# Re-split of the adjacency columns between the TensorE and VectorE transpose paths, with whole-chunk pipelining in place of two-block units and a shared SBUF buffer for the D and T rings

A Trainium2 kernel in raw Bass, reviewed for correctness before it was run.

## The reference

~~~python
import numpy as np
import jax
import jax.numpy as jnp
def _softmax(x, axis=-1):
    return jax.nn.softmax(x, axis=axis)
def _gelu(x):
    return jax.nn.gelu(x, approximate=True)
def _silu(x):
    return jax.nn.silu(x)
def _sigmoid(x):
    return jax.nn.sigmoid(x)
def _layernorm(x, axis=-1, eps=1e-05):
    m = jnp.mean(x, axis=axis, keepdims=True)
    v = jnp.var(x, axis=axis, keepdims=True)
    return (x - m) / jnp.sqrt(v + eps)
def _scatter_add(tgt, idx, src, axis=0):
    return tgt.at[idx].add(src)
def _segment_sum(src, seg, n):
    return jax.ops.segment_sum(src, seg, n)
kernel_name = 'mk_adj_resnorm_d1_adj_r2_b730fe'
def setup_inputs(seed: int=0):
    np.random.seed(seed)
    _w = jnp.asarray
    def _rec_inputs():
        import jax
        import jax.numpy as jnp
        _gk = jax.random.key(seed)
        x = -0.001003 + 1 * jax.random.normal(jax.random.fold_in(_gk, 1), (8192, 128), jnp.float32)
        _w = (1.0 + jnp.arange(8192, dtype=jnp.float32)) ** (-0.5)
        _w = _w / _w.mean()
        _pij = jnp.clip(0.000488281 * _w[:, None] * _w[None, :], 0.0, 1.0)
        _a = jax.random.uniform(jax.random.fold_in(_gk, 2), (8192, 8192)) < _pij
        _af = _a.astype(jnp.float32)
        _af = _af * jax.random.uniform(jax.random.fold_in(_gk, 3), (8192, 8192), jnp.float32, 0.05, 0.999999)
        adj = _af
        return (x, adj)
    x, adj = _rec_inputs()
    def _L0_gnn_setup():
        import jax, jax.numpy as jnp
        import numpy as np
        N = 3072
        HID = 128
        T = 350
        DENSITY = 0.05
        key = jax.random.key(seed)
        k1, k2, k3, k4, k5, k6 = jax.random.split(key, 6)
        h = jax.random.normal(k1, (N, HID), dtype=jnp.float32)
        a = jax.random.uniform(k2, (N, N), dtype=jnp.float32)
        mask = jax.random.uniform(k3, (N, N)) < DENSITY
        adj = jnp.where(mask, a, 0.0)
        simlar = jax.random.normal(k4, (N, N), dtype=jnp.float32)
        s = 1.0 / np.sqrt(HID)
        W_proj = jax.random.uniform(k5, (HID, HID), minval=-s, maxval=s, dtype=jnp.float32)
        b_proj = jnp.zeros((HID,), dtype=jnp.float32)
        W_gcn = jax.random.uniform(k6, (HID, HID), minval=-s, maxval=s, dtype=jnp.float32)
        b_gcn = jnp.zeros((HID,), dtype=jnp.float32)
        return {'h': h, 'adj': adj, 'simlar': simlar, 'W_proj': W_proj, 'b_proj': b_proj, 'W_gcn': W_gcn, 'b_gcn': b_gcn}
    _L0_gnn_all = _L0_gnn_setup()
    _L0_gnn_in = {k: v for k, v in _L0_gnn_all.items() if k in ('W_proj', 'b_proj', 'W_gcn', 'b_gcn')}
    del _L0_gnn_all
    return {'x': x, 'adj': adj, 'L0_gnn_W_proj': _L0_gnn_in['W_proj'], 'L0_gnn_b_proj': _L0_gnn_in['b_proj'], 'L0_gnn_W_gcn': _L0_gnn_in['W_gcn'], 'L0_gnn_b_gcn': _L0_gnn_in['b_gcn']}
def reference(x, adj, L0_gnn_W_proj, L0_gnn_b_proj, L0_gnn_W_gcn, L0_gnn_b_gcn):
    import jax
    import jax.numpy as jnp
    def _L0_gnn_ref(h, adj, simlar, W_proj, b_proj, W_gcn, b_gcn):
        import jax, jax.numpy as jnp
        import numpy as np
        N = 3072
        HID = 128
        T = 350
        DENSITY = 0.05
        sim = jnp.tanh(adj * simlar)
        filt = sim * (adj > 0).astype(sim.dtype)
        vals, idx = jax.lax.top_k(filt, T)
        nnz = jnp.sum(filt != 0, axis=1)
        keep = jnp.arange(T)[None, :] < nnz[:, None]
        rows = jnp.arange(filt.shape[0])[:, None]
        new_adj = jnp.zeros_like(filt).at[rows, idx].set(jnp.where(keep, vals, 0.0))
        h2 = jnp.tanh(h @ W_proj + b_proj)
        feat = jax.nn.relu(new_adj @ (h2 @ W_gcn) + b_gcn)
        return feat
    x = _layernorm(x + _L0_gnn_ref(x, adj, adj, L0_gnn_W_proj, L0_gnn_b_proj, L0_gnn_W_gcn, L0_gnn_b_gcn), axis=-1)
    return x
_drawn_inputs = setup_inputs
def setup_inputs(seed=0):
    import zlib
    import numpy as np
    out = dict(_drawn_inputs(seed))
    spreads = {'L0_gnn_b_proj': (0.0, 0.1), 'L0_gnn_b_gcn': (0.0, 0.1)}
    factors = {}
    for name, (base, spread) in spreads.items():
        noise = np.random.default_rng([zlib.crc32(name.encode()), seed]).standard_normal(out[name].shape)
        drawn = base * np.exp(spread * noise) if base else spread * noise
        out[name] = jnp.asarray(drawn.astype(out[name].dtype))
    for name, factor in factors.items():
        out[name] = (out[name] * factor).astype(out[name].dtype)
    return out
~~~

## The kernel before

This version passed the check below.

~~~python
from contextlib import ExitStack
import concourse.bass as bass
import concourse.mybir as mybir
from concourse.alu_op_type import AluOpType as ALU
F32 = mybir.dt.float32
BF16 = mybir.dt.bfloat16
I32 = mybir.dt.int32
ACT = mybir.ActivationFunctionType
AX = mybir.AxisListType
TOP = 350
EPS = 1e-5
D = 128
GROUP = 512
TILES = GROUP // D
CHUNK = 2048
P_COLS = 768
D_COLS = CHUNK - P_COLS
QUARTER = D_COLS // 4
P_BLOCKS = P_COLS // D
D_BLOCKS = D_COLS // D
BLOCKS = P_BLOCKS + D_BLOCKS
UNIT = 2
UNITS = P_BLOCKS // UNIT
LAG = 2
P_RING, D_RING, T_RING, F_RING, U_RING = 4, 2, 2, 4, 3
D_SHARE = [(D_BLOCKS * u // UNITS, D_BLOCKS * (u + 1) // UNITS) for u in range(UNITS)]
STEP_BITS = 30
def build(nc, x, adj, w_proj, b_proj, w_gcn, b_gcn, eye, same_row, out):
    N = x.shape[0]
    GROUPS = N // GROUP
    PAIRS = GROUPS // 2
    CHUNKS = N // CHUNK
    PAIR_CHUNKS = 2 * CHUNKS
    PAIR_UNITS = PAIR_CHUNKS * UNITS
    ROW_TILES = N // D
    assert PAIR_CHUNKS % P_RING == 0 and PAIR_UNITS % F_RING == 0 and PAIR_UNITS % U_RING == 0 and PAIRS >= 2
    ctx = ExitStack()
    with ctx:
        def sb(name, shape, dt=F32):
            return ctx.enter_context(nc.sbuf_tensor(name, shape, dt))
        def sem(name):
            return ctx.enter_context(nc.semaphore(name))
        p_tiles = sb("p_tiles", [D, P_RING, TILES * P_COLS])
        d_tiles = sb("d_tiles", [D, D_RING, 16 * QUARTER])
        t_tiles = sb("t_tiles", [D, T_RING, D_BLOCKS * GROUP])
        f_tiles = sb("f_tiles", [D, F_RING, UNIT * GROUP])
        g_sb = sb("g_sb", [D, CHUNKS, BLOCKS, D])
        junk = sb("junk", [D, max(16 * QUARTER, TILES * P_COLS)], BF16)
        x_sb = sb("x_sb", [D, 2, GROUP])
        feat = sb("feat", [D, GROUP])
        y_sb = sb("y_sb", [D, 2, GROUP])
        o_sb = sb("o_sb", [D, 2, GROUP])
        eye_sb = sb("eye_sb", [D, D])
        same_sb = sb("same_sb", [D, D])
        wp_sb = sb("wp_sb", [D, D])
        wg_sb = sb("wg_sb", [D, D])
        bp_sb = sb("bp_sb", [D, 1])
        bg_sb = sb("bg_sb", [D, 1])
        stats = sb("stats", [D, TILES, 6])
        mean = sb("mean", [D, 2, TILES])
        diff = sb("diff", [D, TILES])
        m2 = sb("m2", [D, TILES])
        var_eps = sb("var_eps", [D, 2, TILES])
        centred = sb("centred", [D, GROUP])
        rstd = sb("rstd", [D, TILES])
        minus_half = sb("minus_half", [D, TILES])
        p_count = sb("p_count", [D, GROUPS * CHUNKS])
        d_count = sb("d_count", [D, GROUPS * CHUNKS])
        bound = sb("bound", [D, GROUPS * CHUNKS])
        bound_group = sb("bound_group", [D, GROUPS])
        bound_max = sb("bound_max", [D, 1])
        bound_all = sb("bound_all", [1, 1])
        over_i = sb("over_i", [1, 1], I32)
        x_all = g_sb
        h2_t = t_tiles[:, :, :].rearrange("p s n -> p (s n)")[:, 0:N]
        x_t = f_tiles
        acc = ctx.enter_context(nc.psum_tensor("acc", [D, 2, GROUP], F32))
        tp = ctx.enter_context(nc.psum_tensor("tp", [D, U_RING, UNIT, GROUP], F32))
        tp_bank = tp[:, :, :, :].rearrange("p s u n -> p (s u) n")
        consts_loaded = sem("consts_loaded")
        x_chunk_loaded = [sem(f"x_chunk_loaded{c}") for c in range(CHUNKS)]
        xt_ready = sem("xt_ready")
        xt_copied = sem("xt_copied")
        pre_ready = sem("pre_ready")
        h2_ready = sem("h2_ready")
        g_ready = sem("g_ready")
        g_copied = sem("g_copied")
        half_set = sem("half_set")
        p_loaded = [sem(f"p_loaded{s}") for s in range(P_RING)]
        d_loaded = [sem(f"d_loaded{s}") for s in range(D_RING)]
        x_loaded = [sem(f"x_loaded{s}") for s in range(2)]
        p_squared = sem("p_squared")
        d_squared = sem("d_squared")
        d_turned = sem("d_turned")
        d_filtered = sem("d_filtered")
        d_used = sem("d_used")
        p_counted = sem("p_counted")
        d_counted = sem("d_counted")
        unit_turned = sem("unit_turned")
        unit_filtered = sem("unit_filtered")
        unit_used = sem("unit_used")
        feat_ready = sem("feat_ready")
        feat_turned = sem("feat_turned")
        y_ready = sem("y_ready")
        stats_ready = sem("stats_ready")
        mv_ready = sem("mv_ready")
        norm_step = sem("norm_step")
        o_ready = sem("o_ready")
        o_stored = [sem(f"o_stored{s}") for s in range(2)]
        bound_mm = sem("bound_mm")
        bound_step = sem("bound_step")
        bound_turned = sem("bound_turned")
        flag_ready = sem("flag_ready")
        e_loaded = sem("e_loaded")
        e_squared = sem("e_squared")
        e_filtered = sem("e_filtered")
        e_step = sem("e_step")
        e_kept = sem("e_kept")
        e_turned = sem("e_turned")
        e_copied = sem("e_copied")
        e_acc = sem("e_acc")
        e_y = sem("e_y")
        e_mv = sem("e_mv")
        e_pool = sem("e_pool")
        e_out = sem("e_out")
        e_stored = sem("e_stored")
        block = ctx.enter_context(nc.Block())
        adj_rows = adj.rearrange("(g t p) n -> g p t n", p=D, t=TILES)
        adj_strips = adj.rearrange("(g i c) n -> g c i n", c=32, i=16)
        x_rows = x.rearrange("(g t p) d -> g p t d", p=D, t=TILES)
        out_rows = out.rearrange("(g t p) d -> g p t d", p=D, t=TILES)
        flat_p = p_tiles[:, :, :].rearrange("p s n -> p (s n)")
        flat_d = d_tiles[:, :, :].rearrange("p s n -> p (s n)")
        flat_t = t_tiles[:, :, :].rearrange("p s n -> p (s n)")
        e_a = flat_p[:, 0:N]
        e_f = flat_d[:, 0:N]
        e_b = flat_t[:, 0:N]
        EXACT_STEPS = 2 + 6 * STEP_BITS + 11
        thr_i = sb("thr_i", [D, 1], I32)
        cand_i = sb("cand_i", [D, 1], I32)
        bit_i = sb("bit_i", [D, 1], I32)
        ok_i = sb("ok_i", [D, 1], I32)
        cnt = sb("cnt", [D, 1])
        need = sb("need", [D, 1])
        def exact_rows(dve, V, moments):
            with dve.Fori(0, ROW_TILES) as t:
                base = t * EXACT_STEPS
                thr_f, cand_f = thr_i[:, :].bitcast(F32), cand_i[:, :].bitcast(F32)
                dve.wait_ge(e_loaded, 48 * t + 48)
                V.scalar_tensor_tensor(e_b, e_a, 0.0, e_a, ALU.max, ALU.mult).then_inc(e_squared, 1)
                dve.wait_ge(e_filtered, t + 1)
                V.memset(thr_i[:, :], 0).then_inc(e_step, 1)
                V.memset(bit_i[:, :], 1 << (STEP_BITS - 1)).then_inc(e_step, 1)
                with dve.Fori(0, STEP_BITS) as b:
                    at = base + 2 + 6 * b
                    dve.wait_ge(e_step, at)
                    V.tensor_tensor(cand_i[:, :], thr_i[:, :], bit_i[:, :], ALU.bitwise_or).then_inc(e_step, 1)
                    dve.wait_ge(e_step, at + 1)
                    V.tensor_scalar(e_f, e_a, cand_f, None, ALU.is_ge, ALU.add, accum_out=cnt[:, :]).then_inc(e_step, 1)
                    dve.wait_ge(e_step, at + 2)
                    V.tensor_scalar(ok_i[:, :], cnt[:, :], float(TOP), -1.0, ALU.is_ge, ALU.mult).then_inc(e_step, 1)
                    dve.wait_ge(e_step, at + 3)
                    V.tensor_tensor(ok_i[:, :], ok_i[:, :], bit_i[:, :], ALU.bitwise_and).then_inc(e_step, 1)
                    dve.wait_ge(e_step, at + 4)
                    V.tensor_tensor(thr_i[:, :], thr_i[:, :], ok_i[:, :], ALU.bitwise_or).then_inc(e_step, 1)
                    V.tensor_single_scalar(bit_i[:, :], bit_i[:, :], 1, ALU.logical_shift_right).then_inc(e_step, 1)
                at = base + 2 + 6 * STEP_BITS
                dve.wait_ge(e_step, at)
                V.tensor_scalar(e_f, e_a, thr_f, None, ALU.is_gt, ALU.add, accum_out=cnt[:, :]).then_inc(e_step, 1)
                dve.wait_ge(e_step, at + 1)
                V.tensor_scalar(need[:, :], cnt[:, :], -1.0, float(TOP), ALU.mult, ALU.add).then_inc(e_step, 1)
                V.tensor_scalar(e_f, e_a, thr_f, None, ALU.is_equal).then_inc(e_step, 1)
                dve.wait_ge(e_step, at + 3)
                V.tensor_tensor_scan(e_b, e_f, e_f, 0.0, ALU.add, ALU.max).then_inc(e_step, 1)
                dve.wait_ge(e_step, at + 4)
                V.scalar_tensor_tensor(e_f, e_b, need[:, :], e_f, ALU.is_le, ALU.mult).then_inc(e_step, 1)
                dve.wait_ge(e_step, at + 5)
                V.scalar_tensor_tensor(e_b, e_a, thr_f, e_f, ALU.is_gt, ALU.add).then_inc(e_step, 1)
                dve.wait_ge(e_step, at + 6)
                for c in range(CHUNKS):
                    lo, mid, hi = c * CHUNK, c * CHUNK + P_COLS, (c + 1) * CHUNK
                    V.tensor_tensor(e_f[:, lo:mid], e_a[:, lo:mid], e_b[:, lo:mid], ALU.mult)
                    ins = V.tensor_tensor(e_f[:, mid:hi].rearrange("p (b q r) -> p q b r", q=4, r=32),
                                          e_a[:, mid:hi].rearrange("p (q b r) -> p q b r", q=4, r=32),
                                          e_b[:, mid:hi].rearrange("p (q b r) -> p q b r", q=4, r=32), ALU.mult)
                ins.then_inc(e_kept, 1)
                for n in range(ROW_TILES // 4):
                    m = t * (ROW_TILES // 4) + n
                    dve.wait_ge(e_turned, m + 1)
                    if n == 0:
                        dve.wait_ge(e_kept, t + 1)
                    V.tensor_copy(e_b[:, n * GROUP:(n + 1) * GROUP], tp_bank[:, n % 2, :]).then_inc(e_copied, 1)
                dve.wait_ge(e_acc, t + 1)
                V.tensor_tensor(feat[:, 0:D], acc[:, 0, 0:D], x_sb[:, 1, 0:D], ALU.add).then_inc(e_y, 1)
                dve.wait_ge(e_y, 2 * t + 1)
                V.scalar_tensor_tensor(y_sb[:, 0, 0:D], feat[:, 0:D], 0.0, x_sb[:, 0, 0:D], ALU.max, ALU.add)\
                    .then_inc(e_y, 1)
                dve.wait_ge(e_y, 2 * t + 2)
                V.bn_stats(stats[:, 0, :], y_sb[:, 0, 0:D]).then_inc(e_step, 1)
                moments(e_step, at + 7, 0, 1, e_mv)
        @block.sync
        def _(sp):
            for dst, src in ((eye_sb[:, :], eye), (wp_sb[:, :], w_proj), (wg_sb[:, :], w_gcn), (same_sb[:, :], same_row),
                             (bp_sb[:, :], b_proj.rearrange("(d a) -> d a", a=1)),
                             (bg_sb[:, :], b_gcn.rearrange("(d a) -> d a", a=1))):
                sp.dma_start(dst, src).then_inc(consts_loaded, 16)
            for c in range(CHUNKS):
                sp.dma_start(x_all[:, c, 0:P_BLOCKS, :],
                             x[c * CHUNK:c * CHUNK + P_COLS, :].rearrange("(b p) d -> p b d", p=D))\
                    .then_inc(x_chunk_loaded[c], 16)
                for q in range(4):
                    at = c * CHUNK + P_COLS + q * QUARTER
                    sp.dma_start(x_all[32 * q:32 * q + 32, c, P_BLOCKS:, :],
                                 x[at:at + QUARTER, :].rearrange("(b r) d -> r b d", r=32))\
                        .then_inc(x_chunk_loaded[c], 16)
            def load_pair(i):
                for h in range(2):
                    g = 2 * i + h
                    sp.wait_ge(y_ready, g + 1)
                    sp.dma_start(x_sb[:, h, :].rearrange("p (t d) -> p t d", t=TILES),
                                 x_rows[bass.ds(g, 1)].rearrange("a p t d -> (a p) t d")).then_inc(x_loaded[h], 16)
                    for c in range(CHUNKS):
                        kk = h * CHUNKS + c
                        k = i * PAIR_CHUNKS + kk
                        sp.wait_ge(unit_turned, UNITS * (k + 1))
                        sp.wait_ge(p_counted, k + 1)
                        sp.dma_start(p_tiles[:, kk % P_RING, :].rearrange("p (t n) -> p t n", t=TILES),
                                     adj_rows[bass.ds(g, 1)].rearrange("a p t n -> (a p) t n")[
                                         :, :, c * CHUNK:c * CHUNK + P_COLS]).then_inc(p_loaded[kk % P_RING], 16)
                        sp.wait_ge(d_turned, k + 1)
                        sp.wait_ge(d_counted, k + 1)
                        strips = adj_strips[bass.ds(g, 1)].rearrange("a c i n -> (a c) i n")
                        for q in range(4):
                            at = c * CHUNK + P_COLS + q * QUARTER
                            sp.dma_start(d_tiles[32 * q:32 * q + 32, kk % D_RING, :].rearrange("c (i n) -> c i n", i=16),
                                         strips[:, :, at:at + QUARTER]).then_inc(d_loaded[kk % D_RING], 16)
            with sp.Fori(0, PAIRS) as i:
                load_pair(i)
            sp.wait_ge(flag_ready, 1)
            over = sp.value_load(over_i[0:1, 0:1])
            with sp.If(over > 0):
                adj_tiles = adj.rearrange("(t p) n -> t p n", p=D)
                x_tiles = x.rearrange("(t p) d -> t p d", p=D)
                with sp.Fori(0, ROW_TILES) as t:
                    sp.wait_ge(e_out, t + 1)
                    sp.dma_start(e_a, adj_tiles[bass.ds(t, 1)].rearrange("a p n -> (a p) n")).then_inc(e_loaded, 16)
                    sp.dma_start(x_sb[:, 0, 0:D], x_tiles[bass.ds(t, 1)].rearrange("a p n -> (a p) n"))\
                        .then_inc(e_loaded, 16)
                    sp.dma_start(x_sb[:, 1, 0:D], b_gcn.rearrange("(a d) -> a d", a=1).broadcast_to([D, D]))\
                        .then_inc(e_loaded, 16)
        @block.vector
        def _(dve):
            V = nc.vector
            dve.sem_inc(d_turned, D_RING)
            for s in range(N // GROUP):
                dve.wait_ge(xt_ready, s + 1)
                if s >= F_RING:
                    dve.wait_ge(pre_ready, s - F_RING + 1)
                V.tensor_copy(x_t[:, s % F_RING, 0:GROUP], tp_bank[:, s % 3, :]).then_inc(xt_copied, 1)
            def finish(g, slot):
                dve.wait_ge(feat_turned, g + 2)
                dve.wait_ge(x_loaded[slot], 8 * (g - slot) + 16)
                dve.wait_ge(o_ready, g + 1)
                V.tensor_tensor(y_sb[:, slot, :], acc[:, slot, :], x_sb[:, slot, :], ALU.add).then_inc(y_ready, 1)
                dve.wait_ge(y_ready, g + 3)
                dve.wait_ge(mv_ready, g + 1)
                for t in range(TILES):
                    V.bn_stats(stats[:, t, :], y_sb[:, slot, t * D:(t + 1) * D]).then_inc(stats_ready, 1)
                moments(stats_ready, (TILES + 4) * g + TILES, slot, TILES, mv_ready)
            def moments(step, at, slot, tiles, done):
                half = stats[:, 0:tiles, :]
                dve.wait_ge(step, at)
                V.tensor_tensor(mean[:, slot, 0:tiles], half[:, :, 1], half[:, :, 4], ALU.add).then_inc(step, 1)
                V.tensor_tensor(diff[:, 0:tiles], half[:, :, 1], half[:, :, 4], ALU.subtract).then_inc(step, 1)
                V.tensor_tensor(m2[:, 0:tiles], half[:, :, 2], half[:, :, 5], ALU.add).then_inc(step, 1)
                dve.wait_ge(step, at + 3)
                V.tensor_scalar(mean[:, slot, 0:tiles], mean[:, slot, 0:tiles], 0.5, None, ALU.mult)
                V.scalar_tensor_tensor(diff[:, 0:tiles], diff[:, 0:tiles], 0.25, diff[:, 0:tiles], ALU.mult, ALU.mult)
                V.tensor_scalar(m2[:, 0:tiles], m2[:, 0:tiles], 1.0 / D, EPS, ALU.mult, ALU.add).then_inc(step, 1)
                dve.wait_ge(step, at + 4)
                V.tensor_tensor(var_eps[:, slot, 0:tiles], m2[:, 0:tiles], diff[:, 0:tiles], ALU.add).then_inc(done, 1)
            def pair(i, first):
                for h in range(2):
                    g = 2 * i + h
                    for c in range(CHUNKS):
                        kk = h * CHUNKS + c
                        k = i * PAIR_CHUNKS + kk
                        a = d_tiles[:, kk % D_RING, :]
                        dve.wait_ge(d_loaded[kk % D_RING], i * (64 * PAIR_CHUNKS // D_RING) + 64 * (kk // D_RING + 1))
                        V.scalar_tensor_tensor(a, a, 0.0, a, ALU.max, ALU.mult).then_inc(d_squared, 1)
                        b = p_tiles[:, kk % P_RING, :]
                        dve.wait_ge(p_loaded[kk % P_RING], i * (16 * PAIR_CHUNKS // P_RING) + 16 * (kk // P_RING + 1))
                        V.scalar_tensor_tensor(b, b, 0.0, b, ALU.max, ALU.mult).then_inc(p_squared, 1)
                        if first and kk == 0:
                            dve.wait_ge(g_ready, CHUNKS * BLOCKS // 4)
                        dve.wait_ge(d_squared, k + 1)
                        dve.wait_ge(d_used, k + 1)
                        turned = t_tiles[:, kk % T_RING, :].rearrange("p (b i r) -> p i b r", i=16, r=32)
                        V.transpose(turned, a.rearrange("p (i b r) -> p i b r", i=16, r=32)).then_inc(d_turned, 1)
                        if c == CHUNKS - 1 and not (first and h == 0):
                            finish(g - 1, 1 - h)
            dve.sem_inc(y_ready, 2)
            dve.sem_inc(mv_ready, 1)
            pair(0, True)
            with dve.Fori(1, PAIRS) as i:
                pair(i, False)
            finish(GROUPS - 1, 1)
            dve.wait_ge(bound_mm, 1)
            dve.wait_ge(p_counted, P_RING + GROUPS * CHUNKS)
            V.tensor_tensor(bound[:, :], acc[:, 0, 0:GROUPS * CHUNKS], p_count[:, :], ALU.add).then_inc(bound_step, 1)
            dve.wait_ge(bound_step, 1)
            V.tensor_reduce(bound_group[:, :], bound[:, :].rearrange("p (g c) -> p g c", c=CHUNKS), AX.X, ALU.add)\
                .then_inc(bound_step, 1)
            dve.wait_ge(bound_step, 2)
            V.tensor_reduce(bound_max[:, :], bound_group[:, :], AX.X, ALU.max).then_inc(bound_step, 1)
            dve.wait_ge(bound_turned, 1)
            V.tensor_reduce(bound_all[:, :], acc[0:1, 1, 0:D], AX.X, ALU.max).then_inc(bound_step, 1)
            dve.wait_ge(bound_step, 4)
            V.tensor_scalar(over_i[:, :], bound_all[:, :], TOP + 0.5, None, ALU.is_gt).then_inc(flag_ready, 1)
            dve.wait_ge(flag_ready, 1)
            over = dve.value_load(over_i[0:1, 0:1])
            dve.wait_ge(o_ready, 2 + GROUPS)
            with dve.If(over > 0):
                exact_rows(dve, V, moments)
        @block.scalar
        def _(act):
            S = nc.scalar
            act.sem_inc(p_counted, P_RING)
            act.sem_inc(d_counted, D_RING)
            act.wait_ge(consts_loaded, 96)
            for s in range(N // GROUP):
                act.wait_ge(pre_ready, s + 1)
                S.activation(h2_t[:, s * GROUP:(s + 1) * GROUP], tp_bank[:, 3 + s % 3, :], ACT.Tanh, bias=bp_sb[:, :])\
                    .then_inc(h2_ready, 1)
            g_flat = g_sb[:, :, :, :].rearrange("p c b d -> p (c b d)")
            for s in range(CHUNKS * BLOCKS // 4):
                act.wait_ge(g_ready, s + 1)
                S.activation(g_flat[:, s * GROUP:(s + 1) * GROUP], tp_bank[:, s % 6, :], ACT.Copy).then_inc(g_copied, 1)
            def filter_d(k, kk):
                act.wait_ge(d_turned, k + 1 + D_RING)
                t = t_tiles[:, kk % T_RING, :]
                S.activation(t, t, ACT.Tanh).then_inc(d_filtered, 1)
            def filter_p(j, jj):
                act.wait_ge(unit_turned, P_RING * UNITS + j + 1)
                act.wait_ge(unit_used, j + 1)
                S.activation(f_tiles[:, jj % F_RING, :], tp[:, jj % U_RING, :, :].rearrange("p u n -> p (u n)"), ACT.Tanh)\
                    .then_inc(unit_filtered, 1)
            def relu(g, slot):
                act.wait_ge(unit_used, F_RING + UNITS * CHUNKS * (g + 1))
                act.wait_ge(feat_turned, g + 1)
                S.activation(feat[:, :], acc[:, slot, :], ACT.Relu, bias=bg_sb[:, :]).then_inc(feat_ready, 1)
            def pair(i, first):
                for h in range(2):
                    g = 2 * i + h
                    for c in range(CHUNKS):
                        kk = h * CHUNKS + c
                        k = i * PAIR_CHUNKS + kk
                        jj = kk * UNITS
                        j = i * PAIR_UNITS + jj
                        filter_d(k, kk)
                        for u in range(UNITS):
                            filter_p(j + u, jj + u)
                            if u == 0:
                                act.wait_ge(d_counted, D_RING + k)
                                act.wait_ge(p_squared, k + 1)
                                S.activation(junk[:, 0:TILES * P_COLS], p_tiles[:, kk % P_RING, :], ACT.Sign,
                                             accum_out=p_count[:, bass.ds(k, 1)]).then_inc(p_counted, 1)
                            if u == 1:
                                act.wait_ge(p_counted, P_RING + k + 1)
                                act.wait_ge(d_squared, k + 1)
                                S.activation(junk[:, 0:16 * QUARTER], d_tiles[:, kk % D_RING, :], ACT.Sign,
                                             accum_out=d_count[:, bass.ds(k, 1)]).then_inc(d_counted, 1)
                            if u == 2 and c == 0 and not (first and h == 0):
                                relu(g - 1, 1 - h)
            pair(0, True)
            with act.Fori(1, PAIRS) as i:
                pair(i, False)
            relu(GROUPS - 1, 1)
            act.wait_ge(flag_ready, 1)
            over = act.value_load(over_i[0:1, 0:1])
            for s in range(2):
                act.wait_ge(o_stored[s], 16 * PAIRS)
            out_tiles = out.rearrange("(t p) d -> t p d", p=D)
            with act.If(over > 0):
                with act.Fori(0, ROW_TILES) as t:
                    act.wait_ge(e_squared, t + 1)
                    S.activation(e_a, e_b, ACT.Tanh).then_inc(e_filtered, 1)
                    act.wait_ge(e_out, t + 2)
                    act.dma_start(out_tiles[bass.ds(t, 1)].rearrange("a p n -> (a p) n"), o_sb[:, 0, 0:D])\
                        .then_inc(e_stored, 16)
                    act.wait_ge(e_stored, 16 * t + 16)
        @block.tensor
        def _(pe):
            T = nc.tensor
            pe.sem_inc(unit_turned, P_RING * UNITS)
            pe.sem_inc(d_used, T_RING)
            pe.sem_inc(unit_used, F_RING)
            pe.sem_inc(feat_turned, 1)
            pe.wait_ge(consts_loaded, 96)
            def project(s):
                pe.wait_ge(xt_copied, s + 1)
                if s >= 3:
                    pe.wait_ge(h2_ready, s - 2)
                T.matmul(tp_bank[:, 3 + s % 3, :], wp_sb[:, :], x_t[:, s % F_RING, 0:GROUP], start=True, stop=True)\
                    .then_inc(pre_ready, 1)
            for s in range(N // GROUP):
                if s * TILES % BLOCKS == 0:
                    pe.wait_ge(x_chunk_loaded[s * TILES // BLOCKS], 80)
                if s >= 3:
                    pe.wait_ge(xt_copied, s - 2)
                for t in range(TILES):
                    ins = T.transpose(tp_bank[:, s % 3, t * D:(t + 1) * D], x_all[:, (s * TILES + t) // BLOCKS, (s * TILES + t) % BLOCKS, :], eye_sb[:, :])
                ins.then_inc(xt_ready, 1)
                if s >= 1:
                    project(s - 1)
            project(N // GROUP - 1)
            for s in range(CHUNKS * BLOCKS // 4):
                if s == 0:
                    pe.wait_ge(h2_ready, N // GROUP)
                if s >= 6:
                    pe.wait_ge(g_copied, s - 5)
                for n in range(4):
                    m = 4 * s + n
                    ins = T.matmul(tp_bank[:, s % 6, n * D:(n + 1) * D], h2_t[:, m * D:(m + 1) * D], wg_sb[:, :],
                                   start=True, stop=True)
                ins.then_inc(g_ready, 1)
            pe.wait_ge(g_copied, CHUNKS * BLOCKS // 4)
            def turn(i, jj):
                kk, u = divmod(jj, UNITS)
                if u == 0:
                    pe.wait_ge(p_squared, i * PAIR_CHUNKS + kk + 1)
                if not (isinstance(i, int) and i == 0 and jj < U_RING):
                    pe.wait_ge(unit_filtered, i * PAIR_UNITS + jj - U_RING + 1)
                rows = p_tiles[:, kk % P_RING, :].rearrange("p (t n) -> p t n", t=TILES)
                for n in range(UNIT):
                    b = u * UNIT + n
                    for t in range(TILES):
                        ins = T.transpose(tp[:, jj % U_RING, n, t * D:(t + 1) * D], rows[:, t, b * D:(b + 1) * D],
                                          eye_sb[:, :])
                ins.then_inc(unit_turned, 1)
            def multiply(i, jj):
                kk, u = divmod(jj, UNITS)
                h, c = divmod(kk, CHUNKS)
                if c == 0 and u == 0:
                    if not (isinstance(i, int) and i == 0):
                        pe.wait_ge(y_ready, 2 * i + h + 1)
                if u == 0:
                    pe.wait_ge(d_filtered, i * PAIR_CHUNKS + kk + 1)
                for b in range(*D_SHARE[u]):
                    ins = T.matmul(acc[:, h, :], g_sb[:, c, P_BLOCKS + b, :],
                                   t_tiles[:, kk % T_RING, b * GROUP:(b + 1) * GROUP],
                                   start=(c == 0 and b == 0), stop=False)
                if u == UNITS - 1:
                    ins.then_inc(d_used, 1)
                pe.wait_ge(unit_filtered, i * PAIR_UNITS + jj + 1)
                last = c == CHUNKS - 1 and u == UNITS - 1
                for n in range(UNIT):
                    ins = T.matmul(acc[:, h, :], g_sb[:, c, u * UNIT + n, :],
                                   f_tiles[:, jj % F_RING, n * GROUP:(n + 1) * GROUP],
                                   start=False, stop=(last and n == UNIT - 1))
                ins.then_inc(unit_used, 1)
            def turn_back(g, slot):
                pe.wait_ge(feat_ready, g + 1)
                for t in range(TILES):
                    ins = T.transpose(acc[:, slot, t * D:(t + 1) * D], feat[:, t * D:(t + 1) * D], eye_sb[:, :])
                ins.then_inc(feat_turned, 1)
            def pair(i, first):
                for jj in range(PAIR_UNITS):
                    turn(i, jj)
                    if jj >= LAG:
                        multiply(i, jj - LAG)
                    elif not first:
                        multiply(i - 1, jj - LAG + PAIR_UNITS)
                    h, at = divmod(jj, CHUNKS * UNITS)
                    if at == UNITS + 1 and not (first and h == 0):
                        turn_back(2 * i + h - 1, 1 - h)
            pair(0, True)
            with pe.Fori(1, PAIRS) as i:
                pair(i, False)
            for jj in range(PAIR_UNITS - LAG, PAIR_UNITS):
                multiply(PAIRS - 1, jj)
            turn_back(GROUPS - 1, 1)
            pe.wait_ge(d_counted, D_RING + GROUPS * CHUNKS)
            pe.wait_ge(y_ready, 2 + GROUPS)
            T.matmul(acc[:, 0, 0:GROUPS * CHUNKS], same_sb[:, :], d_count[:, :], start=True, stop=True).then_inc(bound_mm, 1)
            pe.wait_ge(bound_step, 3)
            T.transpose(acc[0:1, 1, 0:D], bound_max[:, :], eye_sb[:, :]).then_inc(bound_turned, 1)
            pe.wait_ge(flag_ready, 1)
            over = pe.value_load(over_i[0:1, 0:1])
            with pe.If(over > 0):
                with pe.Fori(0, ROW_TILES) as t:
                    pe.wait_ge(e_kept, t + 1)
                    for n in range(ROW_TILES // 4):
                        if n >= 2:
                            pe.wait_ge(e_copied, t * (ROW_TILES // 4) + n - 1)
                        for w in range(4):
                            m = 4 * n + w
                            ins = T.transpose(tp_bank[:, n % 2, w * D:(w + 1) * D], e_f[:, m * D:(m + 1) * D], eye_sb[:, :])
                        ins.then_inc(e_turned, 1)
                    pe.wait_ge(e_copied, (t + 1) * (ROW_TILES // 4))
                    for n in range(ROW_TILES):
                        c, b = divmod(n, BLOCKS)
                        ins = T.matmul(acc[:, 0, 0:D], e_b[:, n * D:(n + 1) * D], g_sb[:, c, b, :],
                                       start=(n == 0), stop=(n == ROW_TILES - 1))
                    ins.then_inc(e_acc, 1)
        @block.gpsimd
        def _(pool):
            G = nc.gpsimd
            G.memset(minus_half[:, :], -0.5).then_inc(half_set, 1)
            pool.sem_inc(o_ready, 2)
            pool.wait_ge(half_set, 1)
            def normalise(g, slot, first):
                y = y_sb[:, slot, :].rearrange("p (t d) -> p t d", t=TILES)
                z = centred[:, :].rearrange("p (t d) -> p t d", t=TILES)
                pool.wait_ge(mv_ready, g + 2)
                G.tensor_tensor(z, y, mean[:, slot, :].unsqueeze(2).broadcast_to([D, TILES, D]), ALU.subtract)\
                    .then_inc(norm_step, 1)
                G.tensor_tensor(rstd[:, :], var_eps[:, slot, :], minus_half[:, :], ALU.pow).then_inc(norm_step, 1)
                if not first:
                    pool.wait_ge(o_stored[slot], 8 * (g - slot))
                pool.wait_ge(norm_step, 2 * g + 2)
                G.tensor_tensor(o_sb[:, slot, :].rearrange("p (t d) -> p t d", t=TILES), z,
                                rstd[:, :].unsqueeze(2).broadcast_to([D, TILES, D]), ALU.mult).then_inc(o_ready, 1)
                pool.wait_ge(o_ready, g + 3)
                pool.dma_start(out_rows[bass.ds(g, 1)].rearrange("a p t d -> (a p) t d"),
                               o_sb[:, slot, :].rearrange("p (t d) -> p t d", t=TILES)).then_inc(o_stored[slot], 16)
            for h in range(2):
                normalise(h, h, True)
            with pool.Fori(1, PAIRS) as i:
                for h in range(2):
                    normalise(2 * i + h, h, False)
            for s in range(2):
                pool.wait_ge(o_stored[s], 16 * PAIRS)
            pool.wait_ge(flag_ready, 1)
            over = pool.value_load(over_i[0:1, 0:1])
            with pool.If(over > 0):
                pool.sem_inc(e_out, 1)
                with pool.Fori(0, ROW_TILES) as t:
                    pool.wait_ge(e_mv, t + 1)
                    G.tensor_tensor(centred[:, 0:D], y_sb[:, 0, 0:D], mean[:, 0, 0:1].broadcast_to([D, D]),
                                    ALU.subtract).then_inc(e_pool, 1)
                    G.tensor_tensor(rstd[:, 0:1], var_eps[:, 0, 0:1], minus_half[:, 0:1], ALU.pow).then_inc(e_pool, 1)
                    pool.wait_ge(e_pool, 2 * t + 2)
                    G.tensor_tensor(o_sb[:, 0, 0:D], centred[:, 0:D], rstd[:, 0:1].broadcast_to([D, D]), ALU.mult)\
                        .then_inc(e_out, 1)
_INS = ["x", "adj", "L0_gnn_W_proj", "L0_gnn_b_proj", "L0_gnn_W_gcn", "L0_gnn_b_gcn"]
def kernel(**inputs):
    import numpy as np
    import concourse.bacc as bacc
    from concourse.bass_utils import run_bass_kernel_spmd
    nc = bacc.Bacc("TRN2", target_bir_lowering=False, num_devices=1)
    row = np.arange(D)
    arrays = {f"in_{name}": np.ascontiguousarray(inputs[name]) for name in _INS}
    arrays["in_eye"] = np.eye(D, dtype=np.float32)
    arrays["in_same_row"] = (row[:, None] % 32 == row[None, :] % 32).astype(np.float32)
    args = [nc.dram_tensor(name, a.shape, mybir.dt.from_np(a.dtype), kind="ExternalInput").ap() for name, a in arrays.items()]
    out = nc.dram_tensor("out_dram", arrays["in_x"].shape, F32, kind="ExternalOutput").ap()
    build(nc, *args, out)
    return run_bass_kernel_spmd(nc, [arrays], core_ids=[0]).results[0]["out_dram"]
~~~

## The change

The change shifts transpose work from TensorE to VectorE: 384 columns of each 2048-column chunk now go through PE transposes and 1664 through 32x32 DVE transposes. With three P blocks per chunk, all of a chunk's PE transposes fit one three-bank PSUM slot, so the two-block units are dropped. One `p_turned`, one `p_filtered` and one `chunk_used` step per chunk replace the unit semaphores. The D and T rings share one tensor so that the exact fallback can lay its three row buffers there, and the `x` load, ReLU and turn-back are moved within the group to keep the queues flowing.

~~~diff
--- before.py
+++ after.py
@@ -12,39 +12,35 @@
 D = 128
 GROUP = 512
 TILES = GROUP // D
 CHUNK = 2048
-P_COLS = 768
+P_COLS = 384
 D_COLS = CHUNK - P_COLS
 QUARTER = D_COLS // 4
 P_BLOCKS = P_COLS // D
 D_BLOCKS = D_COLS // D
 BLOCKS = P_BLOCKS + D_BLOCKS
-UNIT = 2
-UNITS = P_BLOCKS // UNIT
-LAG = 2
-P_RING, D_RING, T_RING, F_RING, U_RING = 4, 2, 2, 4, 3
-D_SHARE = [(D_BLOCKS * u // UNITS, D_BLOCKS * (u + 1) // UNITS) for u in range(UNITS)]
+P_RING, D_RING, T_RING, F_RING, U_RING = 4, 2, 2, 2, 2
 STEP_BITS = 30
 def build(nc, x, adj, w_proj, b_proj, w_gcn, b_gcn, eye, same_row, out):
     N = x.shape[0]
     GROUPS = N // GROUP
     PAIRS = GROUPS // 2
     CHUNKS = N // CHUNK
     PAIR_CHUNKS = 2 * CHUNKS
-    PAIR_UNITS = PAIR_CHUNKS * UNITS
     ROW_TILES = N // D
-    assert PAIR_CHUNKS % P_RING == 0 and PAIR_UNITS % F_RING == 0 and PAIR_UNITS % U_RING == 0 and PAIRS >= 2
+    assert PAIR_CHUNKS % P_RING == 0 and PAIRS >= 2
     ctx = ExitStack()
     with ctx:
         def sb(name, shape, dt=F32):
             return ctx.enter_context(nc.sbuf_tensor(name, shape, dt))
         def sem(name):
             return ctx.enter_context(nc.semaphore(name))
         p_tiles = sb("p_tiles", [D, P_RING, TILES * P_COLS])
-        d_tiles = sb("d_tiles", [D, D_RING, 16 * QUARTER])
-        t_tiles = sb("t_tiles", [D, T_RING, D_BLOCKS * GROUP])
-        f_tiles = sb("f_tiles", [D, F_RING, UNIT * GROUP])
+        dt_tiles = sb("dt_tiles", [D, D_RING + T_RING, D_BLOCKS * GROUP])
+        d_tiles = dt_tiles[:, 0:D_RING, :]
+        t_tiles = dt_tiles[:, D_RING:, :]
+        f_tiles = sb("f_tiles", [D, F_RING, P_BLOCKS * GROUP])
         g_sb = sb("g_sb", [D, CHUNKS, BLOCKS, D])
         junk = sb("junk", [D, max(16 * QUARTER, TILES * P_COLS)], BF16)
         x_sb = sb("x_sb", [D, 2, GROUP])
         feat = sb("feat", [D, GROUP])
@@ -74,9 +70,9 @@
         x_all = g_sb
         h2_t = t_tiles[:, :, :].rearrange("p s n -> p (s n)")[:, 0:N]
         x_t = f_tiles
         acc = ctx.enter_context(nc.psum_tensor("acc", [D, 2, GROUP], F32))
-        tp = ctx.enter_context(nc.psum_tensor("tp", [D, U_RING, UNIT, GROUP], F32))
+        tp = ctx.enter_context(nc.psum_tensor("tp", [D, U_RING, P_BLOCKS, GROUP], F32))
         tp_bank = tp[:, :, :, :].rearrange("p s u n -> p (s u) n")
         consts_loaded = sem("consts_loaded")
         x_chunk_loaded = [sem(f"x_chunk_loaded{c}") for c in range(CHUNKS)]
         xt_ready = sem("xt_ready")
@@ -92,14 +88,13 @@
         p_squared = sem("p_squared")
         d_squared = sem("d_squared")
         d_turned = sem("d_turned")
         d_filtered = sem("d_filtered")
-        d_used = sem("d_used")
         p_counted = sem("p_counted")
         d_counted = sem("d_counted")
-        unit_turned = sem("unit_turned")
-        unit_filtered = sem("unit_filtered")
-        unit_used = sem("unit_used")
+        p_turned = sem("p_turned")
+        p_filtered = sem("p_filtered")
+        chunk_used = sem("chunk_used")
         feat_ready = sem("feat_ready")
         feat_turned = sem("feat_turned")
         y_ready = sem("y_ready")
         stats_ready = sem("stats_ready")
@@ -128,14 +123,10 @@
         adj_rows = adj.rearrange("(g t p) n -> g p t n", p=D, t=TILES)
         adj_strips = adj.rearrange("(g i c) n -> g c i n", c=32, i=16)
         x_rows = x.rearrange("(g t p) d -> g p t d", p=D, t=TILES)
         out_rows = out.rearrange("(g t p) d -> g p t d", p=D, t=TILES)
-        flat_p = p_tiles[:, :, :].rearrange("p s n -> p (s n)")
-        flat_d = d_tiles[:, :, :].rearrange("p s n -> p (s n)")
-        flat_t = t_tiles[:, :, :].rearrange("p s n -> p (s n)")
-        e_a = flat_p[:, 0:N]
-        e_f = flat_d[:, 0:N]
-        e_b = flat_t[:, 0:N]
+        flat = dt_tiles[:, :, :].rearrange("p s n -> p (s n)")
+        e_a, e_f, e_b = (flat[:, n * N:(n + 1) * N] for n in range(3))
         EXACT_STEPS = 2 + 6 * STEP_BITS + 11
         thr_i = sb("thr_i", [D, 1], I32)
         cand_i = sb("cand_i", [D, 1], I32)
         bit_i = sb("bit_i", [D, 1], I32)
@@ -215,15 +206,12 @@
                         .then_inc(x_chunk_loaded[c], 16)
             def load_pair(i):
                 for h in range(2):
                     g = 2 * i + h
-                    sp.wait_ge(y_ready, g + 1)
-                    sp.dma_start(x_sb[:, h, :].rearrange("p (t d) -> p t d", t=TILES),
-                                 x_rows[bass.ds(g, 1)].rearrange("a p t d -> (a p) t d")).then_inc(x_loaded[h], 16)
                     for c in range(CHUNKS):
                         kk = h * CHUNKS + c
                         k = i * PAIR_CHUNKS + kk
-                        sp.wait_ge(unit_turned, UNITS * (k + 1))
+                        sp.wait_ge(p_turned, k + 1)
                         sp.wait_ge(p_counted, k + 1)
                         sp.dma_start(p_tiles[:, kk % P_RING, :].rearrange("p (t n) -> p t n", t=TILES),
                                      adj_rows[bass.ds(g, 1)].rearrange("a p t n -> (a p) t n")[
                                          :, :, c * CHUNK:c * CHUNK + P_COLS]).then_inc(p_loaded[kk % P_RING], 16)
@@ -233,8 +221,12 @@
                         for q in range(4):
                             at = c * CHUNK + P_COLS + q * QUARTER
                             sp.dma_start(d_tiles[32 * q:32 * q + 32, kk % D_RING, :].rearrange("c (i n) -> c i n", i=16),
                                          strips[:, :, at:at + QUARTER]).then_inc(d_loaded[kk % D_RING], 16)
+                        if c == 1:
+                            sp.wait_ge(y_ready, g + 1)
+                            sp.dma_start(x_sb[:, h, :].rearrange("p (t d) -> p t d", t=TILES),
+                                         x_rows[bass.ds(g, 1)].rearrange("a p t d -> (a p) t d")).then_inc(x_loaded[h], 16)
             with sp.Fori(0, PAIRS) as i:
                 load_pair(i)
             sp.wait_ge(flag_ready, 1)
             over = sp.value_load(over_i[0:1, 0:1])
@@ -293,9 +285,9 @@
                         V.scalar_tensor_tensor(b, b, 0.0, b, ALU.max, ALU.mult).then_inc(p_squared, 1)
                         if first and kk == 0:
                             dve.wait_ge(g_ready, CHUNKS * BLOCKS // 4)
                         dve.wait_ge(d_squared, k + 1)
-                        dve.wait_ge(d_used, k + 1)
+                        dve.wait_ge(chunk_used, k + 1)
                         turned = t_tiles[:, kk % T_RING, :].rearrange("p (b i r) -> p i b r", i=16, r=32)
                         V.transpose(turned, a.rearrange("p (i b r) -> p i b r", i=16, r=32)).then_inc(d_turned, 1)
                         if c == CHUNKS - 1 and not (first and h == 0):
                             finish(g - 1, 1 - h)
@@ -325,8 +317,9 @@
         @block.scalar
         def _(act):
             S = nc.scalar
             act.sem_inc(p_counted, P_RING)
+            act.sem_inc(p_filtered, U_RING)
             act.sem_inc(d_counted, D_RING)
             act.wait_ge(consts_loaded, 96)
             for s in range(N // GROUP):
                 act.wait_ge(pre_ready, s + 1)
@@ -339,40 +332,35 @@
             def filter_d(k, kk):
                 act.wait_ge(d_turned, k + 1 + D_RING)
                 t = t_tiles[:, kk % T_RING, :]
                 S.activation(t, t, ACT.Tanh).then_inc(d_filtered, 1)
-            def filter_p(j, jj):
-                act.wait_ge(unit_turned, P_RING * UNITS + j + 1)
-                act.wait_ge(unit_used, j + 1)
-                S.activation(f_tiles[:, jj % F_RING, :], tp[:, jj % U_RING, :, :].rearrange("p u n -> p (u n)"), ACT.Tanh)\
-                    .then_inc(unit_filtered, 1)
+            def filter_p(k, kk):
+                act.wait_ge(p_turned, P_RING + k + 1)
+                act.wait_ge(chunk_used, k + 1)
+                S.activation(f_tiles[:, kk % F_RING, :], tp[:, kk % U_RING, :, :].rearrange("p u n -> p (u n)"), ACT.Tanh)\
+                    .then_inc(p_filtered, 1)
             def relu(g, slot):
-                act.wait_ge(unit_used, F_RING + UNITS * CHUNKS * (g + 1))
+                act.wait_ge(chunk_used, T_RING + CHUNKS * (g + 1))
                 act.wait_ge(feat_turned, g + 1)
                 S.activation(feat[:, :], acc[:, slot, :], ACT.Relu, bias=bg_sb[:, :]).then_inc(feat_ready, 1)
             def pair(i, first):
                 for h in range(2):
                     g = 2 * i + h
                     for c in range(CHUNKS):
                         kk = h * CHUNKS + c
                         k = i * PAIR_CHUNKS + kk
-                        jj = kk * UNITS
-                        j = i * PAIR_UNITS + jj
                         filter_d(k, kk)
-                        for u in range(UNITS):
-                            filter_p(j + u, jj + u)
-                            if u == 0:
-                                act.wait_ge(d_counted, D_RING + k)
-                                act.wait_ge(p_squared, k + 1)
-                                S.activation(junk[:, 0:TILES * P_COLS], p_tiles[:, kk % P_RING, :], ACT.Sign,
-                                             accum_out=p_count[:, bass.ds(k, 1)]).then_inc(p_counted, 1)
-                            if u == 1:
-                                act.wait_ge(p_counted, P_RING + k + 1)
-                                act.wait_ge(d_squared, k + 1)
-                                S.activation(junk[:, 0:16 * QUARTER], d_tiles[:, kk % D_RING, :], ACT.Sign,
-                                             accum_out=d_count[:, bass.ds(k, 1)]).then_inc(d_counted, 1)
-                            if u == 2 and c == 0 and not (first and h == 0):
-                                relu(g - 1, 1 - h)
+                        filter_p(k, kk)
+                        if c == 1 and not (first and h == 0):
+                            relu(g - 1, 1 - h)
+                        act.wait_ge(d_counted, D_RING + k)
+                        act.wait_ge(p_squared, k + 1)
+                        S.activation(junk[:, 0:TILES * P_COLS], p_tiles[:, kk % P_RING, :], ACT.Sign,
+                                     accum_out=p_count[:, bass.ds(k, 1)]).then_inc(p_counted, 1)
+                        act.wait_ge(p_counted, P_RING + k + 1)
+                        act.wait_ge(d_squared, k + 1)
+                        S.activation(junk[:, 0:16 * QUARTER], d_tiles[:, kk % D_RING, :], ACT.Sign,
+                                     accum_out=d_count[:, bass.ds(k, 1)]).then_inc(d_counted, 1)
             pair(0, True)
             with act.Fori(1, PAIRS) as i:
                 pair(i, False)
             relu(GROUPS - 1, 1)
@@ -391,11 +379,10 @@
                     act.wait_ge(e_stored, 16 * t + 16)
         @block.tensor
         def _(pe):
             T = nc.tensor
-            pe.sem_inc(unit_turned, P_RING * UNITS)
-            pe.sem_inc(d_used, T_RING)
-            pe.sem_inc(unit_used, F_RING)
+            pe.sem_inc(p_turned, P_RING)
+            pe.sem_inc(chunk_used, T_RING)
             pe.sem_inc(feat_turned, 1)
             pe.wait_ge(consts_loaded, 96)
             def project(s):
                 pe.wait_ge(xt_copied, s + 1)
@@ -424,62 +411,49 @@
                     ins = T.matmul(tp_bank[:, s % 6, n * D:(n + 1) * D], h2_t[:, m * D:(m + 1) * D], wg_sb[:, :],
                                    start=True, stop=True)
                 ins.then_inc(g_ready, 1)
             pe.wait_ge(g_copied, CHUNKS * BLOCKS // 4)
-            def turn(i, jj):
-                kk, u = divmod(jj, UNITS)
-                if u == 0:
-                    pe.wait_ge(p_squared, i * PAIR_CHUNKS + kk + 1)
-                if not (isinstance(i, int) and i == 0 and jj < U_RING):
-                    pe.wait_ge(unit_filtered, i * PAIR_UNITS + jj - U_RING + 1)
+            def turn(i, kk):
+                pe.wait_ge(p_filtered, i * PAIR_CHUNKS + kk + 1)
+                pe.wait_ge(p_squared, i * PAIR_CHUNKS + kk + 1)
                 rows = p_tiles[:, kk % P_RING, :].rearrange("p (t n) -> p t n", t=TILES)
-                for n in range(UNIT):
-                    b = u * UNIT + n
+                for b in range(P_BLOCKS):
                     for t in range(TILES):
-                        ins = T.transpose(tp[:, jj % U_RING, n, t * D:(t + 1) * D], rows[:, t, b * D:(b + 1) * D],
+                        ins = T.transpose(tp[:, kk % U_RING, b, t * D:(t + 1) * D], rows[:, t, b * D:(b + 1) * D],
                                           eye_sb[:, :])
-                ins.then_inc(unit_turned, 1)
-            def multiply(i, jj):
-                kk, u = divmod(jj, UNITS)
+                ins.then_inc(p_turned, 1)
+            def multiply(i, kk):
                 h, c = divmod(kk, CHUNKS)
-                if c == 0 and u == 0:
-                    if not (isinstance(i, int) and i == 0):
-                        pe.wait_ge(y_ready, 2 * i + h + 1)
-                if u == 0:
-                    pe.wait_ge(d_filtered, i * PAIR_CHUNKS + kk + 1)
-                for b in range(*D_SHARE[u]):
-                    ins = T.matmul(acc[:, h, :], g_sb[:, c, P_BLOCKS + b, :],
-                                   t_tiles[:, kk % T_RING, b * GROUP:(b + 1) * GROUP],
-                                   start=(c == 0 and b == 0), stop=False)
-                if u == UNITS - 1:
-                    ins.then_inc(d_used, 1)
-                pe.wait_ge(unit_filtered, i * PAIR_UNITS + jj + 1)
-                last = c == CHUNKS - 1 and u == UNITS - 1
-                for n in range(UNIT):
-                    ins = T.matmul(acc[:, h, :], g_sb[:, c, u * UNIT + n, :],
-                                   f_tiles[:, jj % F_RING, n * GROUP:(n + 1) * GROUP],
-                                   start=False, stop=(last and n == UNIT - 1))
-                ins.then_inc(unit_used, 1)
+                if c == 0 and not (isinstance(i, int) and i == 0):
+                    pe.wait_ge(y_ready, 2 * i + h + 1)
+                pe.wait_ge(d_filtered, i * PAIR_CHUNKS + kk + 1)
+                for b in range(D_BLOCKS):
+                    T.matmul(acc[:, h, :], g_sb[:, c, P_BLOCKS + b, :], t_tiles[:, kk % T_RING, b * GROUP:(b + 1) * GROUP],
+                             start=(c == 0 and b == 0), stop=False)
+                pe.wait_ge(p_filtered, U_RING + i * PAIR_CHUNKS + kk + 1)
+                for b in range(P_BLOCKS):
+                    ins = T.matmul(acc[:, h, :], g_sb[:, c, b, :], f_tiles[:, kk % F_RING, b * GROUP:(b + 1) * GROUP],
+                                   start=False, stop=(c == CHUNKS - 1 and b == P_BLOCKS - 1))
+                ins.then_inc(chunk_used, 1)
             def turn_back(g, slot):
                 pe.wait_ge(feat_ready, g + 1)
                 for t in range(TILES):
                     ins = T.transpose(acc[:, slot, t * D:(t + 1) * D], feat[:, t * D:(t + 1) * D], eye_sb[:, :])
                 ins.then_inc(feat_turned, 1)
             def pair(i, first):
-                for jj in range(PAIR_UNITS):
-                    turn(i, jj)
-                    if jj >= LAG:
-                        multiply(i, jj - LAG)
+                for kk in range(PAIR_CHUNKS):
+                    h, c = divmod(kk, CHUNKS)
+                    turn(i, kk)
+                    if c == min(2, CHUNKS - 1) and not (first and h == 0):
+                        turn_back(2 * i + h - 1, 1 - h)
+                    if kk >= 1:
+                        multiply(i, kk - 1)
                     elif not first:
-                        multiply(i - 1, jj - LAG + PAIR_UNITS)
-                    h, at = divmod(jj, CHUNKS * UNITS)
-                    if at == UNITS + 1 and not (first and h == 0):
-                        turn_back(2 * i + h - 1, 1 - h)
+                        multiply(i - 1, PAIR_CHUNKS - 1)
             pair(0, True)
             with pe.Fori(1, PAIRS) as i:
                 pair(i, False)
-            for jj in range(PAIR_UNITS - LAG, PAIR_UNITS):
-                multiply(PAIRS - 1, jj)
+            multiply(PAIRS - 1, PAIR_CHUNKS - 1)
             turn_back(GROUPS - 1, 1)
             pe.wait_ge(d_counted, D_RING + GROUPS * CHUNKS)
             pe.wait_ge(y_ready, 2 + GROUPS)
             T.matmul(acc[:, 0, 0:GROUPS * CHUNKS], same_sb[:, :], d_count[:, :], start=True, stop=True).then_inc(bound_mm, 1)
~~~

## The check

The check is the build for the chip, then a run in the instruction-level simulator with its race detector on. The run must end, and the outputs must be finite and agree with the reference within bounds. The ways it can end:

A. it passes
B. a data race: two accesses to the same memory (SBUF, PSUM or DRAM) that nothing orders, a PSUM bank conflict among them
C. a semaphore race: a wait that different increments can meet, or an increment or clear that is not ordered with a wait and can change what the wait sees
D. deadlock or hang: instructions wait on each other for ever, whether the build finds the cycle, the simulator stops, or the run times out
E. NaN or inf turns up in an output or on the way
F. wrong values: finite, but they differ from the reference by more than the check allows
G. a read of memory that was never written or still holds another tile's data, or an access out of bounds
H. the build refuses the kernel: no space, an operand or instruction that the hardware rules do not allow, or a check of the builder such as low-precision accumulation
I. the chip stops the program with an error

## The review, before the run

Numbers: N=8192, 16 groups, 8 pairs, 4 chunks per group, 8 per pair. P_BLOCKS=3, D_BLOCKS=13, QUARTER=416. Below, k is the global chunk.

**Space.** The large SBUF tensors fall from 190464 to 189440 bytes per partition. The total is about 209 KB, under the roughly 208 KiB (212992 bytes) that the Trainium skill's SBUF page calls usable. PSUM is `acc` 2 banks plus `tp` 2×3, exactly 8. Each matmul output stays in one bank.

**Layout.** 16·416 = 13·512 = 6656, so D and T slots have equal size. The transpose views give b=13 on both sides. `x_all[32q.., c, P_BLOCKS:]` puts 416/32=13 blocks in the matching order. `h2_t` needs 8192 of T's 13312 columns and does not touch the D slots being preloaded.

**Setup with F_RING=2.** Copy s waits `pre_ready` ≥ s-1, so project(s-2) has read the slot. PE issues project(s-2) before transposes(s), so no cycle forms. Banks s%3 and 3+s%3 keep their old guards.

**`tp` slots.** turn(k) waits `p_filtered` ≥ k+1. With 2 preset, that means filter_p(k-2) has read slot k%2. filter_p(k) waits `p_turned` ≥ k+5, which is turn(k). Safe.

**`f_tiles` and `t_tiles`.** filter_p(k) and the DVE transpose both wait `chunk_used` ≥ k+1. With 2 preset, that is multiply(k-2). The increment sits on the last P matmul, after all D matmuls in PE order. multiply(k) waits `d_filtered` k+1 and `p_filtered` 2+k+1. Safe.

**Loads.** p(k) waits turn(k-4) and P count(k-4). d(k) waits transpose(k-2) and D count(k-2). `p_loaded` gains 32 per pair and `d_loaded` 256, matching the waits.

**`acc`.** relu(g-1) waits `chunk_used` ≥ 2+4g, which is multiply(4g-1). turn_back(g-1) waits that ReLU. finish(g-1) waits turn_back. The first matmul of group g+1 waits `y_ready` ≥ g+2, which is finish(g-1). `start` clears the bank's `has_written` bits there, and the other group uses the other bank.

**Deadlock.**
- PE runs turn(4g+1), multiply(4g), turn(4g+2), turn_back(g-1), multiply(4g+1).
- turn_back needs ACT to finish filter_p(4g+1), which needs turn(4g+1) and multiply(4g-1). Both are earlier on PE.
- filter_d(4g+1) needs transpose(4g+1), which also needs only multiply(4g-1).
- turn(4g+2) needs filter_p(4g) and DVE's square, which precedes the blocking transpose.
- SP's moved x load waits finish(g-2), run at chunk 4g-1, whose loads were issued earlier. finish(g) needs that x only at chunk 4g+7.
- Tail: multiply(63), relu(15) and turn_back(15) bring `feat_turned` to 17, and finish(15) then brings `y_ready` to 18, as awaited.

**Semaphore races.** Every preset is done by the engine that later increments that semaphore: `p_filtered` by ACT, `p_turned` and `chunk_used` by PE. Each ring DMA semaphore is awaited at its full count.

**Uninitialised reads.** The rings are fully loaded before use, and all 64 columns of `p_count` and `d_count` are written.

**Least trusted: the fallback flag.** The bound adds 4 rows' counts in P columns and 16 rows' counts in D columns, so a larger D share loosens it. For the heaviest class in group 0 the expected bound rises from about 303 to about 335, against 350.5, with a spread near 18. The flag may therefore fire.

That is not by itself a failure, because the exact path must also be right. `e_a, e_f, e_b` take 24576 of 26624 columns and are disjoint. They are written only after `flag_ready`, which follows the last D count through `bound_mm`, the last multiply and the last transpose. Its column permutation still divides: 1664 = 4·13·32. Its step counts are unchanged.

**Numerics.** Same fp32 operations, with a different summation split.

Chances: A 0.88, B 0.03, C 0.01, D 0.03, E 0.005, F 0.02, G 0.005, H 0.015, I 0.005.

Forecast: A

## The result

The version passed the check.

## Why

Only a pass is shown, so the ordering below is read from the code; the slips named are not run.

**The two-slot rings.** `f_tiles`, `t_tiles` and `tp` each hold two chunks.
- The ACT write of `f_tiles` and the DVE write of `t_tiles` both wait `chunk_used` ≥ k+1. `pe.sem_inc(chunk_used, T_RING)` presets 2, so k+1 means that multiply(k-2) is done.
- The increment sits on the last P matmul, behind all D matmuls of that chunk in PE order. One count can therefore free both buffers.
- For `t_tiles`, waiting for k instead of k+1 would let the transpose of chunk k overwrite a slot that multiply(k-2) may still read. For `f_tiles` the wait for turn(k) already puts multiply(k-2) first, because PE issues it before turn(k).

**The PSUM slots.** `turn` waits `pe.wait_ge(p_filtered, i * PAIR_CHUNKS + kk + 1)`. With `act.sem_inc(p_filtered, U_RING)`, that is filter_p(k-2), the last reader of slot k%2. `multiply` adds `U_RING` to its own wait, so it waits for filter_p(k) itself. Without the preset, the first `turn` would wait for a tanh that itself waits for that `turn`. Without `U_RING` in `multiply`, the matmul could read `f_tiles` before filter_p(k) has written it.

**The turn-back.** In PE order for group g: turn(4g), multiply(4g-1), turn(4g+1), multiply(4g), turn(4g+2), turn_back(g-1). The ReLU waits `act.wait_ge(chunk_used, T_RING + CHUNKS * (g + 1))`, here for group g-1. That count is reached at multiply(4g-1), ahead of turn_back(g-1), so this wait closes no cycle. With turn_back at c == 0 it would stand before multiply(4g-1), and PE would wait for a ReLU that needs a matmul later in PE's own code.

**DVE's tail of a group.** finish(g-1) follows transpose(4g+3) and precedes the squares of chunk 4g+4. It waits for turn_back(g-1). PE issues that before multiply(4g+1), which transpose(4g+3) needs anyway.

**The moved x load.** SP waits `y_ready` ≥ g+1, which with the preset of 2 means finish(g-2). DVE runs that at chunk 4g-1, whose loads SP has already issued. The new data is first read by finish(g), at chunk 4g+7 or, for the last group, after the loop. So `x_sb` is not overwritten early, and the wait closes no cycle.

**Space and shape.** PSUM is 2 + 2×3 = 8 banks, with no room left. The five large SBUF tensors come to 189440 bytes per partition, against 190464 for the six before. 16×416 and 13×512 both give 6656, so one shared tensor serves both rings.

**The fallback.** `e_a, e_f, e_b` occupy 24576 of 26624 columns, without overlap. Through these views the memory is written only after `flag_ready`. That follows `bound_mm`, which PE issues after its last multiply and after waiting for the last D count.

**Not settled.** The larger D share raises the expected bound for the heaviest class of group 0 to about 335, against 350.5. The result does not say whether the flag fired. If it did not, the new fallback layout was built but never executed. Speed is not shown either.

## On a chip

The pass leaves open how the kernel behaves and how fast it runs on a chip; no chip run is shown. The Trainium skill's PSUM page says that two engines on one bank and quadrant at once raise an error instead of being arbitrated, and by the code every such pair here is kept apart by a semaphore wait.

## The review in hindsight

The forecast was right. The deciding step was to write out PE's order around the moved `turn_back` and to see that everything it needs is "earlier on PE". Turning each preset into a chunk number (k-2 for the two-slot rings, k-4 for the P loads) then closed the buffer reuse.

There is a real gap. The deadlock list covers DVE's squares before a blocking transpose, but it does not say that finish(g-1) stands between transpose(4g+3) and the squares of chunk 4g+4. It therefore never follows turn(4g+4) back through that finish to turn_back(g-1). The chain is sound, but it was left open.

The fallback paragraph was useful: it saw that the new split changes how likely the flag is, and went on to check the exact path. The result does not confirm that path, because nothing shows which branch ran.

## What to carry to other kernels

When several fine-grained semaphores are merged into one per-chunk count, check that the single increment can fire only after the last reader of every buffer it frees has finished, and turn each wait minus its preset into a chunk number. When a step moves within a software pipeline, write out each engine's order around it and check that what it waits for stands earlier on every engine in the chain. When a split feeds a run-time bound, recompute the bound, since a pass does not show which branch was taken.
